# A change to a kernel

A Trainium2 kernel in raw Bass. Each change is traced through the code before it is run; then its result is given, and at the end why.

## The inputs

From the reference program:

~~~python
kernel_name = 'mk_xattn_ffn_d2_seqx_r4_06b957'
~~~

The reference program's inputs, by name, type and shape:

~~~text
x: float32 [4, 512, 512]
fside_BxS2xS2_0: float32 [4, 512, 512]
ctx_1024: float32 [4, 512, 256]
L0_ffn_lut: float32 [16]
L0_ffn_gate_idx: int32 [1376, 512]
L0_ffn_up_idx: int32 [1376, 512]
L0_ffn_down_idx: int32 [512, 1376]
L1_xattn_in_proj_w: float32 [512, 256]
L1_xattn_conv_w: float32 [512, 1, 4]
L1_xattn_conv_b: float32 [512]
L1_xattn_x_proj_w: float32 [48, 512]
L1_xattn_dt_proj_w: float32 [512, 16]
L1_xattn_dt_proj_b: float32 [512]
L1_xattn_A_log: float32 [512, 16]
L1_xattn_D: float32 [512]
L1_ffn_gate_w: float32 [512, 32]
L1_ffn_w_gate: float32 [32, 512, 192]
L1_ffn_w_up: float32 [32, 512, 192]
L1_ffn_w_down: float32 [32, 192, 512]
~~~

## The kernel

This version passes the check below. Parts that the changes do not touch are left out, as marked.

~~~python
import math
from contextlib import ExitStack
import concourse.bass as bass
from concourse import mybir
P = 128
F32 = mybir.dt.float32
F32R = mybir.dt.float32r
BF16 = mybir.dt.bfloat16
I32 = mybir.dt.int32
U32 = mybir.dt.uint32
ALU = mybir.AluOpType
ACT = mybir.ActivationFunctionType
AX_X = mybir.AxisListType.X
NB, S, D = 4, 512, 512
DC = D // P
TT = S // P
# ... lines 17 to 21 left out
INTER = 1376
CH = -(-INTER // P)
LAST = INTER - (CH - 1) * P
WCH = 2 * D + D
EPS = 1e-5
PITCH = 560
NOBODY = 65536
class Link:
    def __init__(self, eng, sem, base=0):
        self.eng, self.sem, self.base, self.n = eng, sem, base, 0
# ... lines 32 to 34 left out
        self.eng.wait_ge(self.sem, self.base + self.n)
START = 4
# ... lines 37 to 49 stand in the diff
                  zero[:, :].unsqueeze(1).to_broadcast([P, n, PITCH])).then_inc(filled, 16)
MAGIC = 1.5 * 2.0 ** 23
# ... lines 52 to 56 left out
WHALVES = 2 * CH
# ... lines 58 to 88 left out
class PairUses:
    def __init__(self):
        self.first, self.readers, self.count = {}, [], {"act": [], "dve": []}
# ... lines 92 to 97 left out
        self.first[n, stage] = len(self.readers)
# ... lines 99 to 101 left out
    def __call__(self, n, stage):
        return range(self.first[n, stage], self.first[n, stage] + pairs_of(n, stage))
    def read(self, n, stage):
        return self.readers[self.first[n, stage] + pairs_of(n, stage) - 1][1]
# ... lines 106 to 112 stand in the diff
        def sem(name):
            return ctx.enter_context(nc.semaphore("front_" + name))
        ident = sb("ident", [P, P], F32)
        ident2 = sb("ident2", [P, ROWS_H], F32)
        ones = sb("ones", [P, P], F32)
        eps = sb("eps_col", [P, 1], F32)
        power = sb("power", [P, TT], F32)
# ... lines 120 to 148 left out
        xt = sb("xt", [P, 2, TT, D], F32)
        wt = sb("wt", [P, TT, D], F32)
        ct = sb("ct", [P, TT, GU], F32)
        xn = sb("xn", [P, TT, D], F32)
# ... lines 153 to 161 left out
        stats = sb("stats", [P, TT, 6], F32)
        mv = sb("mv", [P, TT, 2], F32)
        rstd = sb("rstd", [P, TT], F32)
        nmr = sb("nmr", [P, TT], F32)
# ... lines 166 to 185 left out
        dve_link = sem("dve_link")
        pick_made = sem("pick_made")
# ... lines 188 to 194 stand in the diff
        u_ready = sem("u_ready")
        low_ready = sem("low_ready")
# ... lines 197 to 208 left out
        var_ready = sem("var_ready")
        rstd_ready = sem("rstd_ready")
# ... lines 211 to 233 left out
        def _(sp):
# ... lines 235 to 282 left out
            for t in range(SLOTS + 8):
# ... lines 284 to 299 left out
                if po == 22 and pb < NB:
# ... lines 301 to 308 stand in the diff
            sp.wait_ge(x1_out, 16 * NB)
            sp.wait_ge(filled, 16 * (FILLS + 2))
        @block.gpsimd
        def _(pool):
# ... lines 313 to 315 left out
            nc.gpsimd.memset(ident[:, :], 0.0).then_inc(pool_made, 1)
# ... lines 317 to 329 left out
            link = Link(pool, pool_link)
            def scale_and_shift(b):
                pool.wait_ge(var_ready, b + 1)
                link(nc.gpsimd.tensor_tensor(rstd[:, :], mv[:, :, 1], eps[:, :].to_broadcast([P, TT]), ALU.add))
                link(nc.gpsimd.tensor_tensor(rstd[:, :], rstd[:, :], power[:, :], ALU.pow))
                link(nc.gpsimd.tensor_tensor(nmr[:, :], mv[:, :, 0], rstd[:, :], ALU.mult))
                nc.gpsimd.tensor_tensor(nmr[:, :], zero[:, :], nmr[:, :], ALU.subtract).then_inc(rstd_ready, 1)
# ... lines 337 to 484 left out
            def normalise(b):
                act.wait_ge(rstd_ready, b + 1)
                for t in range(TT):
                    nc.scalar.activation(xn[:, t, :], xt[:, b % 2, t, :], ACT.Identity, bias=nmr[:, t:t + 1],
                                         scale=rstd[:, t:t + 1]).then_inc(xn_ready, 1)
# ... lines 490 to 524 left out
            def exponent(b, k):
                own = slice(2 * k, 2 * k + 2)
                act.wait_ge(abs_ready, DC * b + 2 * k + 2)
                nc.scalar.activation(e[:, own, :], w1[:, own, :], ACT.Exp, scale=-1.0).then_inc(exp_ready, 1)
                act.wait_ge(exp_ready, 2 * b + k + 1)
                nc.scalar.activation(w1[:, own, :], e[:, own, :], ACT.Identity, bias=one[:, :]).then_inc(plus_one, 1)
# ... lines 531 to 621 left out
            def moments(b):
                dve.wait_ge(x_in[b % 2], 16 * (b // 2) + 16)
                for t in range(TT):
                    last = nc.vector.bn_stats(stats[:, t, :], xt[:, b % 2, t, :])
                link(last)
                for t in range(TT):
                    last = nc.vector.bn_aggr(mv[:, t, :], stats[:, t, :])
                last.then_inc(var_ready, 1)
# ... lines 630 to 762 left out
HT = TT // 2
HALVES = 2 * CH
# ... lines 765 to 773 left out
E_N = 32
F = 192
F2 = F - P
TOP = 8
TILES = NB * TT
# ... lines 779 to 783 left out
GUC = 3 * P
EW = DC * GUC
RW = EW + 2 * D
UNIT = 576
HALF_U = UNIT // 2
NT = -(-UNIT // P)
TILE_ROWS = [min(P, UNIT - P * j) for j in range(NT)]
OVER_T = 4
OVER_R = (CAP - UNIT) // OVER_T
# ... lines 793 to 795 left out
MBUF = 4
# ... lines 797 to 804 left out
        self.nc, self.prefix, self.at, self.end = nc, prefix, first, end
# ... lines 806 to 811 left out
def halves_of_slot(g):
# ... lines 813 to 816 left out
    return [HALVES * b + done + k for k in range(1 if l in ONE_IN else 2)]
def downs_of_slot(g):
    l = g % UNITS
    if l == Z_SLOT - 1:
# ... lines 821 to 827 stand in the diff
        sems, over_sems = [], []
        def sem(name):
            sems.append(ctx.enter_context(nc.semaphore("late_" + name)))
            return sems[-1]
        def over_sem(name):
            over_sems.append(ctx.enter_context(nc.semaphore("over_" + name)))
# ... lines 834 to 841 left out
        ident = few("ident", [P, P], F32)
        eps = few("eps_col", [P, 1], F32)
        power = few("power", [P, TT], F32)
# ... lines 845 to 847 left out
        stats = few("stats", [P, 3, TT, 6], F32)
        mv = few("mv", [P, 3, TT, 2], F32)
        rstd = few("rstd", [P, 3, TT], F32)
        nmr = few("nmr", [P, 3, TT], F32)
        sb = Place(nc, "mix_", state_at, weight_at)
# ... lines 853 to 857 left out
        sb = Place(nc, "moe_", state_at, weight_at)
        XB = sb("XB", [P, TILES, PITCH], F32)
# ... lines 860 to 862 left out
        sb = Place(nc, "moe_", state_at + TILES * PITCH * 4, weight_at)
        rT = sb("rT", [P, 2, DC, S], F32)
        sb = Place(nc, "mix_", weight_at, half_at)
# ... lines 866 to 869 left out
        sb = Place(nc, "moe_", weight_at, half_at)
        whi = sb("whi", [P, 2, RW], F32R)
        wlo = sb("wlo", [P, 2, RW], F32R)
        sb = Place(nc, "mix_", half_at, row_at)
# ... lines 874 to 878 left out
        sb = Place(nc, "moe_", half_at, row_at)
        rows_in = sb("xt", [P, RING, D], F32)
        ha = sb("ha", [P, 2, HALF_U], F32)
        hc = sb("hc", [P, 2, HALF_U], F32)
        sb = Place(nc, "mix_", row_at, LAST_BYTE)
        xn = sb("xn", [P, TT, D], F32)
        y = sb("y", [P, 2, TT, D], F32)
        xt = sb("xt", [P, 2, TT, D], F32)
        x2 = sb("x2", [P, TT, D], F32)
        sb = Place(nc, "moe_", row_at, small_at)
# ... lines 889 to 891 left out
        sb = Place(nc, "moe_", small_at, small_at + 16384)
        onesb = sb("onesb", [P, P], BF16)
        tri = sb("tri", [P, P], BF16)
        last_rowi = sb("last_rowi", [P, E_N], I32)
        last_row = sb("last_row", [P, E_N], F32)
        gw = sb("gw", [P, DC, E_N], F32)
        mx = sb("mx", [P, TILES], F32)
        pr = sb("pr", [P, TILES, E_N], F32)
# ... lines 900 to 906 stand in the diff
        total = sb("total", [P, TILES], F32)
        most = sb("most", [P, 1], F32)
# ... lines 909 to 911 left out
        sb = Place(nc, "moe_", small_at + 16384, LAST_BYTE)
        ys = sb("ys", [P, YBUF, D], F32)
        sb = Place(nc, "moe_", state_at, state_at + TILES * PITCH * 4)
        yl = sb("yl", [P, LATE, D], F32)
        late_id = sb("late_id", [P, LATE, 2], F32)
        G = ctx.enter_context(nc.psum_tensor("mix_G", [P, 2, 2, HALF], F32))
        Dp = ctx.enter_context(nc.psum_tensor("mix_Dp", [P, TT, S], F32))
        YY = ctx.enter_context(nc.psum_tensor("mix_YY", [P, 2, S], F32))
# ... lines 920 to 925 stand in the diff
        x_in = [sem(f"x_in{i}") for i in range(2)]
# ... lines 927 to 932 left out
        var_ready = [sem(f"var_ready{i}") for i in range(3)]
        rstd_ready = [sem(f"rstd_ready{i}") for i in range(3)]
        norm_ready = [sem(f"norm_ready{i}") for i in range(3)]
# ... lines 936 to 942 left out
        h_ready = sem("h_ready")
        hhi_ready = sem("hhi_ready")
        hlo_ready = sem("hlo_ready")
        half_done = sem("half_done")
# ... lines 947 to 952 left out
        y_copied = sem("y_copied")
        x2_ready = sem("x2_ready")
        tz_ready = sem("tz_ready")
        zz_ready = sem("zz_ready")
        zT_ready = sem("zT_ready")
        yz_ready = sem("yz_ready")
        x3_ready = sem("x3_ready")
        x3_out = sem("x3_out")
        xn_out = sem("xn_out")
# ... lines 962 to 966 left out
        rT_copied = sem("rT_copied")
        logits_ready = sem("logits_ready")
# ... lines 969 to 975 stand in the diff
        flag_ready = sem("flag_ready")
        where_ready = sem("where_ready")
        meta_ready = sem("meta_ready")
        sent = [sem(f"sent{k}") for k in range(TOP)]
# ... lines 980 to 985 left out
        e_xT_ready = sem("e_xT_ready")
# ... lines 987 to 1044 left out
        def _(sp):
# ... lines 1046 to 1064 left out
            def load_c(b, q):
                if b > 0:
                    sp.wait_ge(prod_ready, 2 * (UNITS * (b - 1) + GROUPS * (DC - 1) + q + 1))
                sp.dma_start(Cb[:, q, :, :],
                             s["BC"][b][NST + NG * q:NST + NG * q + NG, :].unsqueeze(0).to_broadcast([P, NG, S])
                             ).then_inc(c_in[q], 16)
            def load_x(b):
                if b > 1:
# ... lines 1073 to 1083 stand in the diff
                             s["W"][j % CH].rearrange("p (v n) -> p v n", v=2)[:, :, UPW:WCH]).then_inc(dn_in[j % DNBUF], 16)
            def store_x3(b):
                sp.wait_ge(x3_ready, b + 1)
                sp.dma_start(out[b].rearrange("(t p) n -> p t n", p=P), x2[:, :, :]).then_inc(x3_out, 16)
            def store_xn(b):
                sp.wait_ge(norm_ready[2], TT * b + TT)
                sp.dma_start(s["XN"][b].rearrange("(t p) n -> p t n", p=P), x2[:, :, :]).then_inc(xn_out, 16)
# ... lines 1091 to 1230 left out
        def _(pool):
# ... lines 1232 to 1238 left out
            link = Link(pool, pool_link)
            def inputs_product(g):
# ... lines 1241 to 1249 left out
                nc.gpsimd.tensor_tensor(st[:, g % STBUF, :, :], Bb[:, q, :, :],
                                        du[:, k % 2, :].unsqueeze(1).to_broadcast([P, NG, S]),
                                        ALU.mult).then_inc(dbu_ready, 1)
            def scale_and_shift(w, n):
                pool.wait_ge(var_ready[w], n + 1)
                link(nc.gpsimd.tensor_tensor(rstd[:, w, :], mv[:, w, :, 1], eps[:, :].to_broadcast([P, TT]), ALU.add))
                link(nc.gpsimd.tensor_tensor(rstd[:, w, :], rstd[:, w, :], power[:, :], ALU.pow))
                link(nc.gpsimd.tensor_tensor(nmr[:, w, :], mv[:, w, :, 0], rstd[:, w, :], ALU.mult))
                nc.gpsimd.tensor_tensor(nmr[:, w, :], zero[:, :], nmr[:, w, :], ALU.subtract).then_inc(rstd_ready[w], 1)
            def z_by_tanh(b, t):
                pool.wait_ge(tz_ready, TT * b + t + 1)
                tz = xt[:, b % 2, t, :]
                nc.gpsimd.tensor_tensor(tz, tz, xn[:, t, :], ALU.mult).then_inc(zz_ready, 1)
            def constants():
                pool.wait_ge(x3_ready, NB - 1)
                nc.gpsimd.memset(onesb[:, :], 1.0).then_inc(made, 1)
                nc.gpsimd.memset(tri[:, :], 1.0).then_inc(made, 1)
# ... lines 1267 to 1274 left out
            def sends(b, k):
                if b < NB - 1:
                    pool.wait_ge(xb_in[b], 16)
                else:
                    pool.wait_ge(norm_ready[2], TT * NB)
                pool.wait_ge(where_ready, b + 1)
                pool.wait_ge(meta_ready, b + 1)
                for i in range(b * TT, (b + 1) * TT):
                    send(i, k)
# ... lines 1284 to 1316 left out
                    constants()
            pool.wait_ge(prod_ready, 2 * ALL)
# ... lines 1319 to 1335 stand in the diff
            done = 0
            for e in range(DEFER, E_N):
# ... lines 1338 to 1347 left out
                if e == MERGE:
                    pool.wait_ge(late_added, 16 * LATE_TILES)
                    all_out(pool, NT * e + NT)
                    pool.dma_start(out_rows.rearrange("(p r) n -> p (r n)", p=P), s["LS"].rearrange("(p r) n -> p (r n)", p=P),
                                   accum_op=ALU.add, max_dma_last_dim=8192).then_inc(merged, 16)
# ... lines 1353 to 1366 left out
        def _(pe):
# ... lines 1368 to 1454 left out
            def choice_transposes(b, t):
                n = TT * b + t
                if b < NB - 1:
                    if t == 0:
                        pe.wait_ge(xb_in[b], 16)
                    if n < 2:
                        pe.wait_ge(h_ready, NB * HALVES)
                    else:
                        pe.wait_ge(rT_copied, n - 1)
# ... lines 1464 to 1471 stand in the diff
                last.then_inc(rT_ready, 1)
            def logits(b, t):
# ... lines 1474 to 1486 stand in the diff
            def transposes_and_logits(b):
                for t in range(TT + 1):
                    if t < TT:
                        choice_transposes(b, t)
                    if t > 0:
                        logits(b, t - 1)
# ... lines 1493 to 1518 stand in the diff
                n = NT * e + j
# ... lines 1520 to 1526 left out
                last.then_inc(e_xT_ready, 1)
# ... lines 1528 to 1534 left out
            def gate_up(e, i):
# ... lines 1536 to 1540 left out
                if i == 0:
# ... lines 1542 to 1549 stand in the diff
                steps = [(c, w, x) for c in range(DC) for w, x in ((whi, xhi), (whi, xlo), (wlo, xhi))]
                for n, (c, w, x) in enumerate(steps):
                    at = c * GUC + part_i * P
# ... lines 1553 to 1555 left out
            def tile_down(e, j):
# ... lines 1557 to 1561 left out
                    pe.wait_ge(wlo_ready[2], e + 1)
# ... lines 1563 to 1569 stand in the diff
                tok = slice(P * j, P * j + rows)
                w1, w2 = slice(EW, EW + D), slice(EW + D, RW)
                steps = [(ahi[:, q, tok], whi[:, q, w1]), (alo[:, q, tok], whi[:, q, w1]), (ahi[:, q, tok], wlo[:, q, w1]),
                         (chl[:, q, tok], whi[:, q, w2]), (chl[:, q, tok], wlo[:, q, w2])]
# ... lines 1574 to 1582 stand in the diff
                tile_down(e - 1, 2)
                tile_transposes(e + 1, 3)
                tile_down(e - 1, 3)
# ... lines 1586 to 1622 left out
        def _(act):
# ... lines 1624 to 1650 left out
            def skip_path(k):
                act.wait_ge(u_in[k % 2], 16 * (k // 2) + 16)
                nc.scalar.activation(u[:, k % 2, :], u[:, k % 2, :], ACT.Copy,
                                     scale=dskip[:, k % DC:k % DC + 1]).then_inc(ud_ready, 1)
            def copy_y(k):
                b, c = divmod(k, DC)
                act.wait_ge(unit_done, GROUPS * k + GROUPS)
                if b > 1:
                    act.wait_ge(x3_ready, b - 1)
                nc.scalar.activation(y[:, (b + 1) % 2, :, c * P:(c + 1) * P], Y, ACT.Copy).then_inc(y_copied, 1)
            def normalise(w, b, x, t):
                act.wait_ge(rstd_ready[w], b + 1)
                if w == 1:
                    act.wait_ge(xT_ready, DC * min(b + 2, NB))
                elif b > 1:
                    act.wait_ge(zT_ready, TT * (b - 1))
                nc.scalar.activation(xn[:, t, :], x[:, t, :], ACT.Identity, bias=nmr[:, w, t:t + 1],
                                     scale=rstd[:, w, t:t + 1]).then_inc(norm_ready[w], 1)
            def rows_high(b, c):
                act.wait_ge(xT_ready, DC * b + c + 1)
                if b > 0 and c == 0:
                    act.wait_ge(gu_ready, HALVES * b)
                nc.scalar.activation(xThi[:, c, :], Dp[:, c, :], ACT.Copy).then_inc(hi_ready, 1)
            def tanh_z(b, t):
# ... lines 1675 to 1680 stand in the diff
                    act.wait_ge(x3_out, 16 * b + 16)
                nc.scalar.activation(to, x2[:, t, :], ACT.Identity, bias=nmr[:, 2, t:t + 1],
                                     scale=rstd[:, 2, t:t + 1]).then_inc(norm_ready[2], 1)
            def rows_to_columns(b, t):
                n = TT * b + t
                act.wait_ge(rT_ready, n + 1)
                if b > 1 and t == 0:
                    act.wait_ge(logits_ready, b - 1)
                stage = T[:, t % 2, :] if b < NB - 1 else Dp[:, t, :]
                nc.scalar.activation(rT[:, b % 2, :, t * P:(t + 1) * P], stage.rearrange("p (c t) -> p c t", c=DC),
                                     ACT.Copy).then_inc(rT_copied, 1)
            def exponent(b):
                act.wait_ge(shifted, b + 1)
                own = pr[:, b * TT:(b + 1) * TT, :]
                nc.scalar.activation(own, own, ACT.Exp).then_inc(exp_ready, 1)
            def weights_high(e, c):
# ... lines 1697 to 1699 left out
                if e + c == 0:
                    act.wait_ge(half_done, NB * HALVES)
# ... lines 1702 to 1707 left out
            def tile_high(e, j):
# ... lines 1709 to 1719 left out
            def gate_silu(e, h, which):
                m = 6 * e + 3 * h + 2 * which
                act.wait_ge(g_ready, m + 1)
                if e > 0:
                    act.wait_ge(e_hlo_ready, 4 * (e - 1) + 2 * h + which + 1)
                to = hc[0:F2, h, :] if which else ha[:, h, :]
                frm = Dp[0:F2, m % 4, 0:HALF_U] if which else Dp[:, m % 4, 0:HALF_U]
                nc.scalar.activation(to, frm, ACT.Silu).then_inc(silu_ready, 1)
            def inner_high(e, h, which):
                act.wait_ge(e_h_ready, 4 * e + 2 * h + which + 1)
                if e > 1:
                    act.wait_ge(y_ready, NT * (e - 1))
                cols = slice(h * HALF_U, (h + 1) * HALF_U)
                to = chl[0:F2, e % 2, cols] if which else ahi[:, e % 2, cols]
                frm = hc[0:F2, h, :] if which else ha[:, h, :]
                nc.scalar.activation(to, frm, ACT.Copy).then_inc(e_hhi_ready, 1)
# ... lines 1736 to 1752 left out
            def store(e, j):
                if not 0 <= e < DEFER:
                    return
                n = NT * e + j
                at, rows = row_of(n)
                act.wait_ge(ys_ready, n + 1)
                act.dma_start(s["XG"][at:at + rows, 0:D], ys[0:rows, n % YBUF, :]).then_inc(y_stored[n % YBUF], 16)
# ... lines 1760 to 1796 left out
            for i in halves_of_slot(ALL - 1):
# ... lines 1798 to 1826 stand in the diff
                tile_high(e + 1, 1)
                gate_silu(e, 0, 1)
                tile_high(e + 1, 2)
# ... lines 1830 to 1878 left out
        def _(dve):
            dve.wait_ge(pool_made, 5)
            link = Link(dve, dve_link)
            def moments(w, x, ts):
                for t in ts:
                    last = nc.vector.bn_stats(stats[:, w, t, :], x[:, t, :])
                link(last)
            def aggregate(w):
                for t in range(TT):
                    last = nc.vector.bn_aggr(mv[:, w, t, :], stats[:, w, t, :])
                last.then_inc(var_ready[w], 1)
# ... lines 1890 to 1901 left out
            def scan(step):
# ... lines 1903 to 1907 left out
                nc.vector.tensor_tensor_scan(r, dA, r, 0.0, ALU.mult, ALU.add).then_inc(scanned, 1)
            def products(g, part):
# ... lines 1910 to 1914 left out
                nc.vector.tensor_tensor(r, r, Cb[:, l % GROUPS, own, :], ALU.mult).then_inc(prod_ready, 1)
            def residual(b, t):
                if t == 0:
                    dve.wait_ge(half_done, HALVES * b + HALVES)
                    if b > 0:
                        dve.wait_ge(xn_out, 16 * b)
# ... lines 1921 to 1926 stand in the diff
                if c == DC - 1:
                    last.then_inc(lo_ready, 1)
            def gated(b, t):
                if t == 0:
                    dve.wait_ge(zT_ready, TT * b + TT)
                    dve.wait_ge(y_copied, DC * b + DC)
# ... lines 1933 to 1935 left out
                if t == TT - 1:
                    last.then_inc(yz_ready, 1)
            def second_residual(b, t):
                if t == 0:
                    dve.wait_ge(yz_ready, b + 1)
                last = nc.vector.tensor_tensor(x2[:, t, :], x2[:, t, :], y[:, (b + 1) % 2, t, :], ALU.add)
                if t == TT - 1:
# ... lines 1943 to 1956 stand in the diff
                own = slice(b * TT, (b + 1) * TT)
                tiles = range(b * TT, (b + 1) * TT)
# ... lines 1959 to 1961 left out
                link(last)
                for i in tiles:
# ... lines 1964 to 1977 stand in the diff
                link(nc.vector.reciprocal(total[:, own], total[:, own]))
                nc.vector.tensor_tensor(XB[:, own, D + 1:D + 1 + E_N], pr[:, own, :], over_experts(total[:, own]),
                                        ALU.mult).then_inc(meta_ready, 1)
            def place(b):
# ... lines 1982 to 1992 stand in the diff
                    last = nc.vector.max(near[:, i, :], key[:, i, :])
                link(last)
                nc.vector.tensor_scalar(where[:, own, :], near[:, own, :], -1.0, AWAY, ALU.mult, ALU.add).then_inc(where_ready, 1)
            def weights_low(e, c):
                if e == E_N:
                    return
                dve.wait_ge(whi_ready[c], e + 1)
                nc.vector.tensor_tensor(wlo[:, e % 2, part[c]], raw[:, e % 2, part[c]], whi[:, e % 2, part[c]].bitcast(F32),
                                        ALU.subtract).then_inc(wlo_ready[c], 1)
            def tile_low(e, j):
# ... lines 2003 to 2006 left out
                at = slice(P * j, P * j + rows)
# ... lines 2008 to 2011 left out
            def times_up(e, h, which):
                m = 6 * e + 3 * h + 1 + which
                own = slice(0, F2) if which else slice(0, P)
                up = slice(F2, P) if which else slice(0, P)
                t = hc if which else ha
                dve.wait_ge(g_ready, m + 1)
                dve.wait_ge(silu_ready, 4 * e + 2 * h + which + 1)
                nc.vector.tensor_tensor(t[own, h, :], t[own, h, :], Dp[up, m % 4, 0:HALF_U], ALU.mult).then_inc(e_h_ready, 1)
            def inner_low(e, h, which):
                dve.wait_ge(e_hhi_ready, 4 * e + 2 * h + which + 1)
                cols = slice(h * HALF_U, (h + 1) * HALF_U)
                if which:
                    to, hi, frm = chl[F2:P, e % 2, cols], chl[0:F2, e % 2, cols], hc[0:F2, h, :]
                else:
                    to, hi, frm = alo[:, e % 2, cols], ahi[:, e % 2, cols], ha[:, h, :]
                nc.vector.tensor_tensor(to, frm, hi.bitcast(F32), ALU.subtract).then_inc(e_hlo_ready, 1)
            for g in range(ALL):
# ... lines 2029 to 2070 left out
                if l == Z_SLOT + 2 and b > 0:
                    dve.wait_ge(x3_ready, b)
# ... lines 2073 to 2079 left out
                if l == Z_SLOT + 1 and b > 0:
                    second_residual(b - 1, 2)
                    second_residual(b - 1, 3)
                products(g, 1)
# ... lines 2084 to 2131 stand in the diff
                times_up(e, 0, 1)
                tile_low(e + 1, 2)
                inner_low(e, 0, 0)
# ... lines 2135 to 2145 left out
            with dve.If(n > UNIT):
                with dve.Fori(0, E_N) as e:
                    need(dve, o_whi, e, 1)
                    nc.vector.tensor_tensor(wlo[:, 0, :], raw[:, 0, :], whi[:, 0, :].bitcast(F32), ALU.subtract).then_inc(o_wlo, 1)
                    for j in range(OVER_T):
# ... lines 2151 to 2156 left out
                        nc.vector.tensor_tensor(hc[0:F2, 0, 0:OVER_R], hc[0:F2, 0, 0:OVER_R], Dp[F2:P, 2, 0:OVER_R],
                                                ALU.mult).then_inc(o_h, 1)
# ... lines 2159 to 2163 left out
def build(nc, d, out, stage=None):
# ... lines 2165 to 2172 left out
        "XG": nc.dram_tensor("x_by_expert", [XROWS + P, PITCH], F32).ap(),
        "LS": nc.dram_tensor("late_sum", [NB * S, D], F32).ap(),
# ... lines 2175 to 2182 stand in the diff
    idx = np.zeros((CH, P, WCH), np.int32)
    for j in range(CH):
# ... lines 2185 to 2223 left out
~~~

## The check

Each version is built for the chip and then run in the instruction-level simulator with its race detector on. The run must end, and the outputs must be finite and agree with the reference within bounds. A version can fail by a data race, a semaphore race, a deadlock, NaN or inf, wrong values, a read of memory that it has not written, or a refusal by the build. The simulator fills memory that was never written with NaN and refuses most reads of bytes that still belong to an earlier tile.

## Change 1, to the kernel above

~~~diff
--- before.py
+++ after.py
@@ -37,13 +37,19 @@
 def need(eng, sem, n, more=0):
     eng.wait_ge(sem, n + (more + START))
 def start_up(nc, sems, from_zero=()):
+    numbers = sorted(x.num for x in [*sems, *from_zero])
+    runs = []
+    for n in numbers:
+        if runs and runs[-1][1] == n:
+            runs[-1][1] = n + 1
+        else:
+            runs.append([n, n + 1])
     with nc.Block() as block:
         @block.sync
         def _(sp):
-            for x in from_zero:
-                sp.sem_clear(x)
+            for first, end in runs:
+                sp.sem_clear(range(first, end))
             for x in sems:
-                sp.sem_clear(x)
                 sp.sem_inc(x, START)
 def fill(eng, s, zero, i, n, filled):
     eng.dma_start(s["XG"][0:XROWS, :].rearrange("(p r) n -> p r n", p=P)[:, bass.ds(i, n), :],
@@ -106,7 +112,7 @@
 def batch_at(t, at):
     b, o = divmod(t - at, TURN)
     return b if o == 0 and 0 <= b < NB else -1
-def front_block(nc, d, s, filled):
+def front_block(nc, d, s, filled, w_out):
     with ExitStack() as ctx:
         def sb(name, shape, dt):
             return ctx.enter_context(nc.sbuf_tensor("front_" + name, shape, dt))
@@ -188,7 +194,6 @@
         onehot_made = sem("onehot_made")
         slot_done = sem("slot_done")
         evicted = sem("evicted")
-        w_out = [sem(f"w_out{q}") for q in range(2)]
         in_ready = sem("in_ready")
         tap_ready = sem("tap_ready")
         conv_ready = sem("conv_ready")
@@ -301,8 +306,6 @@
                     store_u(pb)
                 if po == 0 and 0 < pb <= NB:
                     store_dt(pb - 1)
-            for q in range(2):
-                sp.wait_ge(w_out[q], 32 * (WHALVES // 2))
             sp.wait_ge(bc_out, 16 * NB)
             sp.wait_ge(u_out, 16 * NB)
             sp.wait_ge(dt_out, 32 * NB)
@@ -821,7 +824,7 @@
         return []
     early = halves_of_slot(g - 3) if l == Z_SLOT else []
     return early + halves_of_slot(g - 2)
-def mix_and_experts_block(nc, d, s, out, filled):
+def mix_and_experts_block(nc, d, s, out, filled, w_out):
     ALL = NB * UNITS
     assert sum(len(halves_of_slot(g)) for g in range(ALL)) == NB * HALVES
     with ExitStack() as ctx:
@@ -900,7 +903,6 @@
         top = sb("top", [P, TILES, TOP], F32)
         rest = sb("rest", [P, TILES, E_N], F32)
         mask = sb("mask", [P, TILES, E_N], BF16)
-        counted = sb("before", [P, TILES + 1, E_N], BF16)
         key = sb("key", [P, TILES, E_N], F32)
         near = sb("near", [P, TILES, TOP], F32)
         where = sb("where", [P, TILES, TOP], U32)
@@ -920,6 +922,9 @@
         dA = YY[:, 0, :]
         Y = YY[:, 1, :].rearrange("p (t n) -> p t n", t=TT)
         T = G[:, :, :, :].rearrange("p q v n -> p q (v n)")
+        def choice_bank(b, ranked, t, end):
+            at = ((b % 2) * 2 + ranked) * TT * E_N
+            return YY[:, b // 2, at + t * E_N:at + end * E_N]
         const_in = sem("const_in")
         pool_made = sem("pool_made")
         a_made = sem("a_made")
@@ -969,7 +974,6 @@
         shifted = sem("shifted")
         exp_ready = sem("exp_ready")
         mask_ready = sem("mask_ready")
-        counted_ready = sem("before_ready")
         rank_ready = sem("rank_ready")
         rank_read = sem("rank_read")
         counts_ready = sem("counts_ready")
@@ -1073,11 +1077,17 @@
                     sp.wait_ge(x3_ready, b - 1)
                 sp.dma_start(xt[:, b % 2, :, :], s["X1"][b].rearrange("(t p) n -> p t n", p=P)).then_inc(x_in[b % 2], 16)
             def load_up(j):
+                if j < CH:
+                    for q in range(2):
+                        sp.wait_ge(w_out[q], 32 * (j + 1))
                 if j >= UPBUF:
                     sp.wait_ge(gu_ready, 2 * (j - UPBUF) + 2)
                 sp.dma_start(wup[:, j % UPBUF, :, :].bitcast(F32),
                              s["W"][j % CH].rearrange("p (v n) -> p v n", v=2)[:, :, 0:UPW]).then_inc(up_in[j % UPBUF], 16)
             def load_down(j):
+                if j < CH:
+                    for q in range(2):
+                        sp.wait_ge(w_out[q], 32 * (j + 1))
                 if j >= DNBUF:
                     sp.wait_ge(half_done, 2 * (j - DNBUF) + 2)
                 sp.dma_start(wdn[:, j % DNBUF, :, :].bitcast(F32),
@@ -1319,17 +1329,11 @@
             nc.gpsimd.iota(XB[:, :, D:D + 1].bitcast(I32), pattern=[[P, TILES], [1, 1]], base=0,
                            channel_multiplier=1).then_inc(ids_made, 1)
             nc.gpsimd.memset(XB[:, :, D + META:PITCH], 0.0).then_inc(ids_made, 1)
-            scale_and_shift(1, NB - 1)
             pool.wait_ge(ids_made, 2)
             pool.wait_ge(filled, 16 * (FILLS + 2))
-            sends(0, 0)
-            sends(0, 1)
-            scale_and_shift(2, NB - 1)
-            for k in range(2):
-                for b in range(1, NB):
-                    sends(b, k)
-            for k in range(2, TOP):
-                pool.wait_ge(e_xT_ready, NT * (k - 2) + 2)
+            for k in range(TOP):
+                if k > 1:
+                    pool.wait_ge(e_xT_ready, NT * (k - 2) + 2)
                 for b in range(NB):
                     sends(b, k)
             pool.wait_ge(x3_out, 16 * NB)
@@ -1464,8 +1468,6 @@
                     stage = T[:, t % 2, :]
                 else:
                     pe.wait_ge(norm_ready[2], n + 1)
-                    if t == 0:
-                        pe.wait_ge(yz_ready, NB)
                     stage = Dp[:, t, :]
                 for c in range(DC):
                     last = nc.tensor.transpose(stage[:, c * P:(c + 1) * P], XB[:, n, c * P:(c + 1) * P], ident[:, :])
@@ -1474,13 +1476,11 @@
                 if b + t == 0:
                     pe.wait_ge(g_in, 16)
                     pe.wait_ge(scanned, NG * ALL)
-                if b == 1 and t == 0:
+                if b == 2 and t == 0:
                     pe.wait_ge(y_copied, NB * DC)
-                if b > 1 and t == 0:
-                    pe.wait_ge(rank_read, b - 1)
                 pe.wait_ge(rT_copied, TT * b + t + 1)
                 for c in range(DC):
-                    last = nc.tensor.matmul(YY[:, b % 2, t * E_N:(t + 1) * E_N], rT[:, b % 2, c, t * P:(t + 1) * P], gw[:, c, :],
+                    last = nc.tensor.matmul(choice_bank(b, 0, t, t + 1), rT[:, b % 2, c, t * P:(t + 1) * P], gw[:, c, :],
                                             start=(c == 0), stop=(c == DC - 1))
                 if t == TT - 1:
                     last.then_inc(logits_ready, 1)
@@ -1493,26 +1493,39 @@
             def ranks(b):
                 if b == 0:
                     pe.wait_ge(made, 4)
+                for i in range(b * TT):
+                    nc.tensor.matmul(choice_bank(b, 1, 0, TT), onesb[:, :],
+                                     mask[:, i, :].unsqueeze(1).to_broadcast([P, TT, E_N]), start=(i == 0), stop=False)
                 pe.wait_ge(mask_ready, b + 1)
-                pe.wait_ge(counted_ready, TT * b + TT)
+                for t in range(TT - 1):
+                    nc.tensor.matmul(choice_bank(b, 1, t + 1, TT), onesb[:, :],
+                                     mask[:, b * TT + t, :].unsqueeze(1).to_broadcast([P, TT - 1 - t, E_N]),
+                                     start=(b + t == 0), stop=False)
                 for t in range(TT):
-                    i = b * TT + t
-                    at = slice((TT + t) * E_N, (TT + t + 1) * E_N)
-                    last = nc.tensor.matmul(YY[:, b % 2, at], tri[:, :], mask[:, i, :], start=True, stop=(i == 0))
-                    if i > 0:
-                        last = nc.tensor.matmul(YY[:, b % 2, at], onesb[:, :], counted[:, i, :], start=False, stop=True)
+                    last = nc.tensor.matmul(choice_bank(b, 1, t, t + 1), tri[:, :], mask[:, b * TT + t, :],
+                                            start=False, stop=(t == TT - 1))
                 last.then_inc(rank_ready, 1)
+            def last_z_transposes(t):
+                if t == 0:
+                    pe.wait_ge(zz_ready, TT * NB)
+                for c in range(DC):
+                    last = nc.tensor.transpose(Dp[:, t, c * P:(c + 1) * P], xt[:, (NB - 1) % 2, c, t * P:(t + 1) * P],
+                                               ident[:, :])
+                last.then_inc(zT_ready, 1)
             transposes_and_logits(0)
+            for t in range(TT):
+                last_z_transposes(t)
             transposes_and_logits(1)
+            transposes_and_logits(2)
             ranks(0)
-            z_transposes(NB - 1)
-            transposes_and_logits(2)
-            ranks(1)
-            ranks(2)
             transposes_and_logits(3)
-            ranks(3)
+            for b in range(1, NB):
+                ranks(b)
+            for i in range(TILES):
+                last = nc.tensor.matmul(choice_bank(0, 0, 0, 1), onesb[:, :], mask[:, i, :],
+                                        start=(i == 0), stop=(i == TILES - 1))
+            last.then_inc(counts_ready, 1)
             pe.wait_ge(rT_copied, TILES)
-            nc.tensor.matmul(Dp[:, 0, 0:E_N], onesb[:, :], counted[:, TILES, :], start=True, stop=True).then_inc(counts_ready, 1)
             def tile_transposes(e, j):
                 if e == E_N:
                     return
@@ -1542,8 +1555,6 @@
                     for c in range(2):
                         pe.wait_ge(whi_ready[c], e + 1)
                         pe.wait_ge(wlo_ready[c], e + 1)
-                if m == 0:
-                    pe.wait_ge(flag_ready, 1)
                 if m >= 4:
                     bank_free(m - 4)
                 cols = slice(h * HALF_U, (h + 1) * HALF_U)
@@ -1563,7 +1574,7 @@
                 pe.wait_ge(e_hhi_ready, 4 * e + (2 if j < 2 else 4))
                 pe.wait_ge(e_hlo_ready, 4 * e + (2 if j < 2 else 4))
                 if n < 2:
-                    pe.wait_ge(rank_read, NB)
+                    pe.wait_ge(flag_ready, 1)
                 else:
                     pe.wait_ge(ys_ready, n - 1)
                 q, rows = e % 2, TILE_ROWS[j]
@@ -1574,9 +1585,19 @@
                 for i, (h, w) in enumerate(steps):
                     last = nc.tensor.matmul(YY[0:rows, n % 2, :], h, w, start=(i == 0), stop=(i == len(steps) - 1))
                 last.then_inc(y_ready, 1)
+            for j in range(3):
+                tile_transposes(0, j)
+            gate_up(0, 0)
+            tile_transposes(0, 3)
+            gate_up(0, 1)
+            tile_transposes(0, 4)
+            for i in range(2, 6):
+                gate_up(0, i)
+            tile_down(0, 0)
+            tile_down(0, 1)
             for j in range(NT):
-                tile_transposes(0, j)
-            for e in range(E_N):
+                tile_transposes(1, j)
+            for e in range(1, E_N):
                 for i in range(3):
                     gate_up(e, i)
                     tile_transposes(e + 1, i)
@@ -1675,6 +1696,15 @@
                 act.wait_ge(norm_ready[1], TT * b + t + 1)
                 act.wait_ge(x2_ready, b + 1)
                 nc.scalar.activation(xt[:, b % 2, t, :], xn[:, t, :], ACT.Tanh, scale=0.5).then_inc(tz_ready, 1)
+            def last_silu(t):
+                act.wait_ge(rstd_ready[1], NB + t // HT)
+                act.wait_ge(x2_ready, NB + t // HT)
+                nc.scalar.activation(xt[:, (NB - 1) % 2, t, :], x2[:, t, :], ACT.Silu, bias=nmr[:, 1, t:t + 1],
+                                     scale=rstd[:, 1, t:t + 1]).then_inc(zz_ready, 1)
+            def last_normalise(t):
+                act.wait_ge(rstd_ready[2], NB + t // HT)
+                nc.scalar.activation(XB[:, (NB - 1) * TT + t, 0:D], x2[:, t, :], ACT.Identity, bias=nmr[:, 2, t:t + 1],
+                                     scale=rstd[:, 2, t:t + 1]).then_inc(norm_ready[2], 1)
             def normalise_for_choice(b, t, to):
                 act.wait_ge(rstd_ready[2], b + 1)
                 if b < NB - 1:
@@ -1798,29 +1828,51 @@
                 tanh(i)
                 high_half(i)
             copy_y(NB * DC - 1)
+            for p in range(TT // HT):
+                for t in range(HT * p, HT * p + HT):
+                    rows_to_columns(0, t)
+                for t in range(HT * p, HT * p + HT):
+                    last_silu(t)
+            exponent(0)
+            rows_to_columns(1, 0)
+            rows_to_columns(1, 1)
+            last_normalise(0)
+            last_normalise(1)
+            rows_to_columns(1, 2)
+            rows_to_columns(1, 3)
+            rows_to_columns(2, 0)
+            rows_to_columns(2, 1)
+            last_normalise(2)
+            last_normalise(3)
+            rows_to_columns(2, 2)
+            rows_to_columns(2, 3)
             for t in range(TT):
-                rows_to_columns(0, t)
-            for t in range(TT):
-                rows_to_columns(1, t)
-            for t in range(TT):
-                normalise(1, NB - 1, x2, t)
-                if t == 0:
-                    exponent(0)
-                tanh_z(NB - 1, t)
-            exponent(1)
-            for t in range(TT):
-                rows_to_columns(2, t)
+                rows_to_columns(3, t)
+            for b in range(1, NB):
+                exponent(b)
             for c in range(3):
                 weights_high(0, c)
-            for t in range(TT):
-                normalise_for_choice(NB - 1, t, XB[:, (NB - 1) * TT + t, 0:D])
-            exponent(2)
-            for t in range(TT):
-                rows_to_columns(3, t)
-            exponent(3)
+            for j in range(3):
+                tile_high(0, j)
+            gate_silu(0, 0, 0)
+            tile_high(0, 3)
+            tile_high(0, 4)
+            gate_silu(0, 0, 1)
+            inner_high(0, 0, 0)
+            inner_high(0, 0, 1)
+            weights_high(1, 0)
+            gate_silu(0, 1, 0)
+            weights_high(1, 1)
+            gate_silu(0, 1, 1)
+            weights_high(1, 2)
+            inner_high(0, 1, 0)
+            result(0, 0)
+            inner_high(0, 1, 1)
+            store(0, 0)
+            result(0, 1)
             for j in range(NT):
-                tile_high(0, j)
-            for e in range(E_N):
+                tile_high(1, j)
+            for e in range(1, E_N):
                 gate_silu(e, 0, 0)
                 store(e - 1, 1)
                 tile_high(e + 1, 0)
@@ -1921,6 +1973,43 @@
                 last = nc.vector.tensor_tensor(x2[:, t, :], xt[:, b % 2, t, :], Dp[:, t, :], ALU.add)
                 if t == TT - 1:
                     last.then_inc(x2_ready, 1)
+            def last_residual(p):
+                tiles = range(HT * p, HT * p + HT)
+                dve.wait_ge(half_done, NB * HALVES - 1 + p)
+                dve.wait_ge(xn_out, 16 * (NB - 1))
+                for t in tiles:
+                    last = nc.vector.tensor_tensor(x2[:, t, :], xt[:, (NB - 1) % 2, t, :], Dp[:, t, :], ALU.add)
+                last.then_inc(x2_ready, 1)
+                dve.wait_ge(x2_ready, NB + p)
+                moments(1, x2, tiles)
+                last_scale(1, tiles)
+            def last_scale(w, tiles):
+                own = slice(tiles[0], tiles[-1] + 1)
+                for t in tiles:
+                    last = nc.vector.bn_aggr(mv[:, w, t, :], stats[:, w, t, :])
+                link(last)
+                link(nc.vector.tensor_scalar(rstd[:, w, own], mv[:, w, own, 1], EPS, -0.5, ALU.add, ALU.mult))
+                nc.vector.scalar_tensor_tensor(out=nmr[:, w, own], in0=mv[:, w, own, 0], scalar=-1.0, in1=rstd[:, w, own],
+                                               op0=ALU.mult, op1=ALU.mult).then_inc(rstd_ready[w], 1)
+            def last_gated(p):
+                tiles = range(HT * p, HT * p + HT)
+                yl_ = y[:, NB % 2, :, :]
+                if p == 0:
+                    dve.wait_ge(y_copied, DC * NB)
+                for t in tiles:
+                    dve.wait_ge(zT_ready, TT * (NB - 1) + t + 1)
+                    last = nc.vector.tensor_tensor(yl_[:, t, :], yl_[:, t, :], Dp[:, t, :], ALU.mult)
+                last.then_inc(yz_ready, 1)
+                dve.wait_ge(yz_ready, NB + p)
+                for t in tiles:
+                    last = nc.vector.tensor_tensor(x2[:, t, :], x2[:, t, :], yl_[:, t, :], ALU.add)
+                if p == TT // HT - 1:
+                    last.then_inc(x3_ready, 1)
+                    dve.wait_ge(x3_ready, NB)
+                else:
+                    link(last)
+                moments(2, x2, tiles)
+                last_scale(2, tiles)
             def rows_low(b, c):
                 dve.wait_ge(hi_ready, DC * b + c + 1)
                 last = nc.vector.tensor_tensor(xTlo[:, c, :], Dp[:, c, :], xThi[:, c, :].bitcast(F32), ALU.subtract)
@@ -1943,14 +2032,10 @@
                     last.then_inc(x3_ready, 1)
             def over_experts(m):
                 return m.unsqueeze(2).to_broadcast([P, TT, E_N])
-            def z_by_tanh(b, t):
-                dve.wait_ge(tz_ready, TT * b + t + 1)
-                tz = xt[:, b % 2, t, :]
-                nc.vector.tensor_tensor(tz, tz, xn[:, t, :], ALU.mult).then_inc(zz_ready, 1)
             def shift(b):
                 own = slice(b * TT, (b + 1) * TT)
                 dve.wait_ge(logits_ready, b + 1)
-                lg = YY[:, b % 2, 0:TT * E_N].rearrange("p (t e) -> p t e", e=E_N)
+                lg = choice_bank(b, 0, 0, TT).rearrange("p (t e) -> p t e", e=E_N)
                 link(nc.vector.tensor_reduce(mx[:, own], lg, AX_X, ALU.max))
                 nc.vector.tensor_tensor(pr[:, own, :], lg, over_experts(mx[:, own]), ALU.subtract).then_inc(shifted, 1)
             def choose(b):
@@ -1964,14 +2049,6 @@
                     last = nc.vector.match_replace(rest[:, i, :], top[:, i, :], pr[:, i, :], -1.0)
                 link(last)
                 nc.vector.tensor_scalar(mask[:, own, :], rest[:, own, :], 0.0, None, ALU.is_lt).then_inc(mask_ready, 1)
-                dve.wait_ge(mask_ready, b + 1)
-                for i in tiles:
-                    if i == 0:
-                        nc.vector.tensor_copy(counted[:, 1, :], mask[:, 0, :]).then_inc(counted_ready, 1)
-                    else:
-                        nc.vector.tensor_tensor(counted[:, i + 1, :], counted[:, i, :], mask[:, i, :],
-                                                ALU.add).then_inc(counted_ready, 1)
-                    dve.wait_ge(counted_ready, i + 1)
             def row_weights(b):
                 own = slice(b * TT, (b + 1) * TT)
                 link(nc.vector.tensor_reduce(total[:, own], top[:, own, :], AX_X, ALU.add))
@@ -1982,11 +2059,12 @@
                 own = slice(b * TT, (b + 1) * TT)
                 tiles = range(b * TT, (b + 1) * TT)
                 dve.wait_ge(rank_ready, b + 1)
-                r = YY[:, b % 2, TT * E_N:2 * TT * E_N].rearrange("p (t e) -> p t e", e=E_N)
+                r = choice_bank(b, 1, 0, TT).rearrange("p (t e) -> p t e", e=E_N)
                 nc.vector.scalar_tensor_tensor(out=key[:, own, :], in0=r, scalar=float(CAP),
                                                in1=last_row[:, :].unsqueeze(1).to_broadcast([P, TT, E_N]),
                                                op0=ALU.min, op1=ALU.subtract).then_inc(rank_read, 1)
                 dve.wait_ge(rank_read, b + 1)
+                dve.wait_ge(mask_ready, b + 1)
                 link(nc.vector.scalar_tensor_tensor(out=key[:, own, :], in0=key[:, own, :], scalar=-1.0,
                                                     in1=mask[:, own, :], op0=ALU.mult, op1=ALU.mult))
                 for i in tiles:
@@ -2084,48 +2162,52 @@
             for i in halves_of_slot(ALL - 1):
                 hidden(i)
                 low_half(i)
-            for t in range(TT):
-                residual(NB - 1, t)
-            dve.wait_ge(x2_ready, NB)
-            moments(1, x2, range(TT))
-            aggregate(1)
             dve.wait_ge(made, 4)
             link(nc.vector.tensor_copy(last_row[:, :], last_rowi[:, :]))
             link(nc.vector.tensor_scalar(last_row[:, :], last_row[:, :], -1.0, AWAY, ALU.mult, ALU.add))
-            link(nc.vector.memset(counted[:, 0, :], 0.0))
+            last_residual(0)
+            last_residual(1)
             shift(0)
+            last_gated(0)
+            last_gated(1)
             choose(0)
+            row_weights(0)
+            place(0)
             shift(1)
-            for t in range(TT):
-                z_by_tanh(NB - 1, t)
-            place(0)
-            row_weights(0)
+            shift(2)
             choose(1)
-            for t in range(TT):
-                gated(NB - 1, t)
-            for t in range(TT):
-                second_residual(NB - 1, t)
-            dve.wait_ge(x3_ready, NB)
-            moments(2, x2, range(TT))
-            aggregate(2)
+            row_weights(1)
             place(1)
-            row_weights(1)
-            shift(2)
+            shift(3)
             choose(2)
+            row_weights(2)
             place(2)
-            row_weights(2)
-            shift(3)
             choose(3)
+            row_weights(3)
             place(3)
-            row_weights(3)
             dve.wait_ge(counts_ready, 1)
-            link(nc.vector.tensor_reduce(most[:, :], Dp[:, 0, 0:E_N], AX_X, ALU.max))
+            link(nc.vector.tensor_reduce(most[:, :], choice_bank(0, 0, 0, 1), AX_X, ALU.max))
             nc.vector.tensor_copy(flag[:, 0, :], most[0:1, :]).then_inc(flag_ready, 1)
             for c in range(3):
                 weights_low(0, c)
+            for j in range(3):
+                tile_low(0, j)
+            tile_low(0, 3)
+            times_up(0, 0, 0)
+            tile_low(0, 4)
+            times_up(0, 0, 1)
+            inner_low(0, 0, 0)
+            inner_low(0, 0, 1)
+            weights_low(1, 0)
+            times_up(0, 1, 0)
+            weights_low(1, 1)
+            times_up(0, 1, 1)
+            weights_low(1, 2)
+            inner_low(0, 1, 0)
+            inner_low(0, 1, 1)
             for j in range(NT):
-                tile_low(0, j)
-            for e in range(E_N):
+                tile_low(1, j)
+            for e in range(1, E_N):
                 tile_low(e + 1, 0)
                 times_up(e, 0, 0)
                 tile_low(e + 1, 1)
@@ -2175,8 +2257,9 @@
     }
     with ExitStack() as whole:
         filled = whole.enter_context(nc.semaphore("rows_filled"))
-        front_block(nc, d, s, filled)
-        mix_and_experts_block(nc, d, s, out, filled)
+        w_out = [whole.enter_context(nc.semaphore(f"w_out{q}")) for q in range(2)]
+        front_block(nc, d, s, filled, w_out)
+        mix_and_experts_block(nc, d, s, out, filled, w_out)
 def lay_out(inputs):
     import numpy as np
     g = {k: np.asarray(v) for k, v in inputs.items()}
~~~

### Trace

1. The hunks, in order.
- `start_up`: semaphores are cleared by ranges of their numbers, then `START` is added to each of `sems`.
- `front_block`, `build`: `w_out` moves to the outer stack, and the front's two final waits on it go.
- `counted` and `counted_ready` go; `choice_bank` lays out YY.
- `load_up`, `load_down`: for j < CH they wait for `w_out[q] >= 32*(j+1)`.
- Pool: both last-batch `scale_and_shift` calls go; the sends become one loop.
- PE: logits and ranks use `choice_bank`; ranks accumulate masks; `last_z_transposes`, counts in YY, and an unrolled expert 0.
- ACT: `last_silu`, `last_normalise`, and a new order.
- DVE: `last_residual`, `last_scale`, `last_gated`, and a new order. They touch x2, stats, mv, rstd, nmr, y, Dp and YY.

2. `start_up`. For numbers 5,6,7,10 the runs become [5,8] and [10,11]. Only the listed numbers are covered, since a run extends only when `runs[-1][1] == n`. Clears come before increments on the one sync stream, and the Block follows. Are `w_out` or `filled` cleared? Neither is created through the late `sem` helpers, so nothing printed puts them in the lists.

3. `w_out`. The old final value was `32 * (WHALVES // 2)` = 32*CH per q, with CH = 11, so 352. The new wait at j=0 needs 32, at j=5 192, at j=10 352. This fits 32 per half, one half per j and q. Could a later half's partial increments meet an earlier wait? The stores and their spacing are left out, so this cannot be closed from the printed lines.

4. `choice_bank`. `at = ((b%2)*2+ranked)*128`. Batch 0 uses YY bank 0 at 0 and 128, batch 1 uses bank 0 at 256 and 384; batches 2 and 3 do the same in bank 1. The end is 512 fp32 columns, exactly one 2 KiB bank. Bank 0 held dA, and logits(0) waits `scanned >= NG*ALL`; bank 1 held Y, and logits(2) waits `y_copied >= NB*DC`.

5. Ranks. Do the start flags damage a group? By the Trainium skill's PSUM page, a first matmul clears bits, not data, over the whole bank. In ranks(0), t=0 starts on columns for tiles 1 to 3. Tile 0's bits are clear, so its `tri` matmul overwrites. Tile 1 gets mask 0, and tile 3 gets masks 0, 1 and 2, each plus its own `tri`. In ranks(2), i=0..7 cover all four tiles, with start at i=0. PE issues no other start in that bank between a group's matmuls, so the sums hold. Earlier masks are ready because ranks(b-1) waited `mask_ready >= b`.

6. Can PE write a bank that DVE reads? logits(1) writes bank 0 columns 256 onward while shift(0) may read columns 0 to 127. The `rank_read` wait is gone, and the old layout kept these in different banks. The PSUM page describes a hardware collision for one bank and quadrant, even at disjoint columns. The bytes are disjoint, so no byte is overtaken. On the printed timing, logits(1) can run while DVE is in shift(0). This stays a possible bank conflict, depending on schedule and on whether the detector looks at banks.

7. Counts. `choice_bank(0,0,0,1)` overwrites logits(0), tile 0. ranks(3) has waited `mask_ready >= 4`; shift(0) precedes that on DVE and was consumed through `shifted`, ACT's `exponent(0)` and choose(0). All 16 masks are summed by `onesb`. `flag_ready` follows the read, and tile_down n<2 waits for it before writing YY. Closed.

8. Last-batch semaphore counts, NB=4. `x2_ready` is 3 beforehand, then 4 and 5, matching `NB + p`. `yz_ready` is 3, then 4 and 5, matching. `rstd_ready[1]` and `[2]` go 3, 4, 5 against ACT's `NB + t // HT` = 4,4,5,5. `zz_ready` goes 12 to 16, and last_z waits 16. `zT_ready` 13 to 16 matches `TT*(NB-1)+t+1`. `norm_ready[2]` reaches 16 for the batch-3 transposes.

9. Is there a cycle? DVE does both residual halves before shift(0), needing only `half_done`. ACT's silus then run between row copies, and PE's T&L(0) needs `rT_copied` up to 2, given by copies 0 and 1. last_z needs the four silus, and DVE's last_gated needs last_z. ACT's exponent(0) needs shift(0), issued before last_gated. last_normalise(0) needs last_gated(0), and place(0) needs ranks(0) after T&L(2), whose ACT copies need nothing of DVE past last_gated(1). exponent(1) needs shift(1), after place(0). The order closes without a cycle.

10. Dp reuse. last_z writes Dp[:, t] after `zz_ready` 16, which follows both residual reads through `rstd_ready[1]`. T&L(3) writes Dp[:, t] after `norm_ready[2] >= n+1`, which follows last_gated for that half. Closed.

11. `last_scale`, arithmetic. The removed path was
`tensor_tensor(rstd, mv var, eps, ALU.add)` then `tensor_tensor(rstd, rstd, power, ALU.pow)`. The new line is
`tensor_scalar(rstd[:, w, own], mv[:, w, own, 1], EPS, -0.5, ALU.add, ALU.mult)`. Does it give an inverse root? The two scalars apply in turn: `place` uses the same form with `-1.0, AWAY, ALU.mult, ALU.add`. So rstd = (var + EPS) * (-0.5). With var = 1 the result is -0.5 where 1 is wanted; with var = 4 it is -2 where 0.5 is wanted. The sign is wrong for every positive variance.

12. Does anything later restore it? nmr = -mean*rstd, from the same rstd, so the centre is right and the scale is wrong. `last_silu` computes Silu(rstd*x + nmr), that is Silu of a negated, rescaled row. `last_normalise` writes XB rows for batch 3 from `rstd[:, 2]`, and these rows feed rT, the logits and the expert inputs. No Pool call overwrites rstd for this batch, since `scale_and_shift(1, NB - 1)` and `(2, NB - 1)` are removed. No printed line inverts the scale.

13. Is the result finite? The product involves no root or division, so NaN is not created there. rstd, nmr and stats are written before use: bn_stats, `link(last)`, bn_aggr, `link(last)`, scale, link, nmr, in order. Softmax shifts by the maximum. Placement is bounded by `ALU.min` with CAP, and a count above UNIT takes the overflow branch.

14. Expert 0 unrolled. Silus, times_up, inner_high and inner_low for e=0 each appear four times. gate_up 0..5 is issued in index order. Tiles 0 to 2 cover rows 0 to 383, enough for the first half's 288 columns. Dp no longer holds counts, so removing the `flag_ready` wait at m=0 is covered by `rT_copied >= TILES`. Closed.

15. Weighing. The multiply in place of the power is certain on every schedule and spoils all of batch 3, a quarter of the output, in gate, normalisation and routing. The same-bank overlap of step 6 and the unseen `w_out` stores are only possible. The forecast is a run that ends with finite outputs far from the reference.

Verdict before the run: it gives wrong values (chance of passing: 3 in 100).

### Result

The version failed with a data race.

~~~text
PsumBankConflict: PSUM bank conflict (core 0): DVE READ(mix_YY) and the earlier PE WRITE(mix_YY) both use PSUM bank 7, partitions 0-31, and nothing orders them: the earlier instruction is PE instruction #5395 and engine DVE is only synchronized with PE instructions through #5375.
Prior Instruction I-12383 :  PE Matmult out=[dt.float32@mix_YY_set+800:[[1024, 128], [1, 32]]] in=[dt.float32@moe_gw_3794_set+96:[[128, 128], [1, 32]], dt.float32@moe_rT_3768_set+3712:[[4096, 128], [1, 128]]] start_tensor_calc=False stop_tensor_calc=True tile_size=(128, 128) tile_position=(0, 0) 
Current Instruction I-23043 : DVE TensorReduce wait:S[late_logits_ready]>=3 out=[dt.float32@moe_mx_3795_set+8:[[16, 128], [1, 4]]] in=[dt.float32@mix_YY_set+512:[[1024, 128], [32, 4], [1, 32]]] op=AluOpType.max axis=AxisListType.X  update:S[late_dve_link]++1
~~~

## Trying a fix

Step 6 names this bank sharing; the failing pair is in bank 7. PE #5395, at YY+800, is logits(3) tile 1; DVE's reduction at +512 is shift(2), synchronized only through #5375. The early mask matmuls of ranks(b) race place and shift likewise. Step 11's wrong operator also needs mending.

~~~diff
--- before.py
+++ after.py
@@ -1479,4 +1479,6 @@
                 if b == 2 and t == 0:
                     pe.wait_ge(y_copied, NB * DC)
+                if b % 2 == 1 and t == 0:
+                    pe.wait_ge(shifted, b)
                 pe.wait_ge(rT_copied, TT * b + t + 1)
                 for c in range(DC):
@@ -1494,8 +1496,8 @@
                 if b == 0:
                     pe.wait_ge(made, 4)
+                pe.wait_ge(mask_ready, b + 1)
                 for i in range(b * TT):
                     nc.tensor.matmul(choice_bank(b, 1, 0, TT), onesb[:, :],
                                      mask[:, i, :].unsqueeze(1).to_broadcast([P, TT, E_N]), start=(i == 0), stop=False)
-                pe.wait_ge(mask_ready, b + 1)
                 for t in range(TT - 1):
                     nc.tensor.matmul(choice_bank(b, 1, t + 1, TT), onesb[:, :],
@@ -1989,5 +1991,5 @@
                     last = nc.vector.bn_aggr(mv[:, w, t, :], stats[:, w, t, :])
                 link(last)
-                link(nc.vector.tensor_scalar(rstd[:, w, own], mv[:, w, own, 1], EPS, -0.5, ALU.add, ALU.mult))
+                link(nc.vector.tensor_scalar(rstd[:, w, own], mv[:, w, own, 1], EPS, -0.5, ALU.add, ALU.pow))
                 nc.vector.scalar_tensor_tensor(out=nmr[:, w, own], in0=mv[:, w, own, 0], scalar=-1.0, in1=rstd[:, w, own],
                                                op0=ALU.mult, op1=ALU.mult).then_inc(rstd_ready[w], 1)
~~~

logits(3) now waits for shifted 3, so shift(2) has read the bank; it needs only logits(2) and ranks(0), both earlier on PE, so no cycle arises. Every mask matmul follows mask_ready b+1, behind DVE's earlier shift and place reads. The power restores the inverse root. Left-out stores behind w_out and the acceptance of pow on DVE remain the risks; a pass is likely. Chance of passing: 80 in 100.

The patched version was refused by the build.

~~~text
DOES NOT COMPILE: (TensorScalarPtr: I-22955)Source Kernel "kernel:"File "kernel.py",line 1993 [INTERNAL_ERROR] [NCC_IXCG864] ISA check failed
 6# 0x00005558A2D1659B in bin/walrus_driver
[cut]
~~~

### A second try, on top of the first

The first patch fell short: its ordering is still untested, and its DVE power is what the build refuses. The message names a TensorScalarPtr at kernel line 1993. Counting from the printed hunk, tensor_scalar in last_scale stands at 1991, and the first patch adds two lines above it. With ALU.mult there, the same statement had reached the simulator; only its second operator differs. The failed ISA check therefore points to ALU.pow, while ALU.mult gives a negated, non-root scale. The repair can supply the power by an instruction already accepted. Pool's scale_and_shift does so for the other batches. It is extended to half a batch: last_scale ends in bn_aggr and raises var_ready[w] to 4 and 5, and Pool raises rstd_ready[w] to 4 and 5, which ACT already expects.

~~~diff
--- before.py
+++ after.py
@@ -1261,10 +1261,11 @@
                                         du[:, k % 2, :].unsqueeze(1).to_broadcast([P, NG, S]),
                                         ALU.mult).then_inc(dbu_ready, 1)
-            def scale_and_shift(w, n):
+            def scale_and_shift(w, n, first=0, count=TT):
+                own = slice(first, first + count)
                 pool.wait_ge(var_ready[w], n + 1)
-                link(nc.gpsimd.tensor_tensor(rstd[:, w, :], mv[:, w, :, 1], eps[:, :].to_broadcast([P, TT]), ALU.add))
-                link(nc.gpsimd.tensor_tensor(rstd[:, w, :], rstd[:, w, :], power[:, :], ALU.pow))
-                link(nc.gpsimd.tensor_tensor(nmr[:, w, :], mv[:, w, :, 0], rstd[:, w, :], ALU.mult))
-                nc.gpsimd.tensor_tensor(nmr[:, w, :], zero[:, :], nmr[:, w, :], ALU.subtract).then_inc(rstd_ready[w], 1)
+                link(nc.gpsimd.tensor_tensor(rstd[:, w, own], mv[:, w, own, 1], eps[:, :].to_broadcast([P, count]), ALU.add))
+                link(nc.gpsimd.tensor_tensor(rstd[:, w, own], rstd[:, w, own], power[:, own], ALU.pow))
+                link(nc.gpsimd.tensor_tensor(nmr[:, w, own], mv[:, w, own, 0], rstd[:, w, own], ALU.mult))
+                nc.gpsimd.tensor_tensor(nmr[:, w, own], zero[:, own], nmr[:, w, own], ALU.subtract).then_inc(rstd_ready[w], 1)
             def z_by_tanh(b, t):
                 pool.wait_ge(tz_ready, TT * b + t + 1)
@@ -1330,4 +1331,7 @@
                            channel_multiplier=1).then_inc(ids_made, 1)
             nc.gpsimd.memset(XB[:, :, D + META:PITCH], 0.0).then_inc(ids_made, 1)
+            for w in (1, 2):
+                for p in range(TT // HT):
+                    scale_and_shift(w, NB - 1 + p, HT * p, HT)
             pool.wait_ge(ids_made, 2)
             pool.wait_ge(filled, 16 * (FILLS + 2))
@@ -1987,11 +1991,7 @@
                 last_scale(1, tiles)
             def last_scale(w, tiles):
-                own = slice(tiles[0], tiles[-1] + 1)
                 for t in tiles:
                     last = nc.vector.bn_aggr(mv[:, w, t, :], stats[:, w, t, :])
-                link(last)
-                link(nc.vector.tensor_scalar(rstd[:, w, own], mv[:, w, own, 1], EPS, -0.5, ALU.add, ALU.pow))
-                nc.vector.scalar_tensor_tensor(out=nmr[:, w, own], in0=mv[:, w, own, 0], scalar=-1.0, in1=rstd[:, w, own],
-                                               op0=ALU.mult, op1=ALU.mult).then_inc(rstd_ready[w], 1)
+                last.then_inc(var_ready[w], 1)
             def last_gated(p):
                 tiles = range(HT * p, HT * p + HT)
~~~

Pool's forms are the ones that built before, on two columns instead of four. Both halves touch disjoint columns, and the counts 4 and 5 match. Pool runs these four calls before any send; DVE's residual and gated halves need no send, so no cycle shows in the printed lines. The bank waits stay as patched. A further hidden race, or left-out code behind w_out, is the remaining risk, so a pass is likely but not certain. Chance of passing: 80 in 100.

The patched version passed the check.

The pass confirms the ordering and Pool's `ALU.pow` only together; the patched version was not run on a chip. It cures both faults, but gives up scaling on DVE and the early mask matmuls. Waits for `shifted` 2 and 4 and `rank_read` 3 before them would keep that overlap. "it needs only logits(2) and ranks(0)" is false: `shift(2)` also follows `shift(1)` and `last_gated`, hence `logits(1)` and `last_z_transposes`, all earlier on PE.

## Why change 1 failed

The rule for the race comes from the message, and the Trainium skill's PSUM page agrees: accesses by two engines to one bank and quadrant must be ordered, even on disjoint columns. Before the change, batches alternated between two banks, and `pe.wait_ge(rank_read, b - 1)` held `logits(b)`, for b > 1, until `place(b - 2)` had read.

The scale is a second fault. An inverse root needs the power -0.5 of the variance plus `EPS`; a product with -0.5 is neither positive nor a root. The refusal adds a build rule: an operator that Pool's `tensor_tensor` takes may fail the ISA check in DVE's `tensor_scalar`. With Pool supplying the power, the version built and passed.

On a chip an overlap in time would raise `PSUM_COLLISION` and spoil the read.

The trace in hindsight. Step 6 had the mechanism but the wrong pair, and doubted "whether the detector looks at banks", which the result settles: it reports a PSUM bank conflict as a data race. `logits(1)` cannot meet `shift(0)`: its `rT_copied >= 5` comes from `rows_to_columns(1, 0)`, which ACT issues after `exponent(0)`, which waits for `shifted`. Applying that test to `logits(3)` shows no such wait, since ACT issues `exponent(1)` to `exponent(3)` after all batch-3 copies.

Step 5 proved the sums and that the earlier masks are ready, but did not ask whether DVE had finished reading the bank. The first matmuls of `ranks(1)` had no wait for `place(0)`.

Step 15 then ranked wrong values first, though outputs are compared only after a run that the race ends. The fault of step 11 is real in the code, but its effect on the outputs was never run. The patched version does not have it: Pool again applies `ALU.pow`.

Step 9 also has a wrong count: `logits(0, 3)` waits for `rT_copied >= 4`, so the transposes and logits of batch 0 need copies 0 to 3, not only 0 and 1. ACT issues copies 2 and 3 after the first two silus, which wait only for `last_residual(0)`, so this adds no cycle. The same step says that the residual halves need "only `half_done`". `last_residual` also waits for `xn_out`, and DVE waits for `made` before it. The passing run shows that these waits close no cycle.

To carry over. When a change packs several batches into one PSUM bank and drops a reuse wait, check for every batch that any two engines' accesses to one bank and quadrant are ordered, by a wait or a chain of waits, whatever the columns. Here that means PE's next write after DVE's last read.
